# A change to a kernel

A Trainium2 kernel in raw Bass. Each change is traced through the code before it is run; then its result is given, and at the end why.

## The inputs

From the reference program:

~~~python
kernel_name = 'mk_decoder_postln_d2_seqx_r4_9e2a17'
~~~

The reference program's inputs, by name, type and shape:

~~~text
x: float32 [16, 128, 256]
ctx_512: float32 [16, 128, 128]
itok_BxS2xS_0_7: int32 [16, 128, 128]
L0_attn_w_attn: float32 [256, 768]
L0_attn_b_attn: float32 [768]
L0_attn_w_proj: float32 [256, 256]
L0_attn_b_proj: float32 [256]
L0_xattn_proj_in: float32 [8, 512, 256]
L0_xattn_proj_out: float32 [8, 256, 512]
L0_ffn_q_w: float32 [256, 256]
L0_ffn_k_w: float32 [256, 256]
L0_ffn_v_w: float32 [256, 256]
L0_ffn_out_w: float32 [256, 256]
L0_ffn_gate_w: float32 [256, 256]
L0_ffn_gate_b: float32 [256]
L0_ffn_scale_w: float32 [16, 16]
L0_ffn_n1_g: float32 [256]
L0_ffn_n1_b: float32 [256]
L0_ffn_n2_g: float32 [256]
L0_ffn_n2_b: float32 [256]
L0_ffn_moe_gate_w: float32 [256, 8]
L0_ffn_moe_gate_b: float32 [8]
L0_ffn_w1: float32 [8, 256, 512]
L0_ffn_b1: float32 [8, 512]
L0_ffn_ln_g: float32 [8, 512]
L0_ffn_ln_b: float32 [8, 512]
L0_ffn_w2: float32 [8, 512, 256]
L0_ffn_b2: float32 [8, 256]
L0_ffn_res_scale: float32 [8]
L1_attn_w_qkv: float32 [768, 256]
L1_attn_w_out: float32 [256, 256]
L1_attn_b_out: float32 [256]
L1_xattn_Wq: float32 [256, 256]
L1_xattn_bq: float32 [256]
L1_xattn_Wk: float32 [128, 256]
L1_xattn_bk: float32 [256]
L1_xattn_Wv: float32 [128, 256]
L1_xattn_bv: float32 [256]
L1_xattn_Wo: float32 [256, 256]
L1_xattn_bo: float32 [256]
L1_ffn_router_w: float32 [256, 8]
L1_ffn_w_gate: float32 [8, 256, 128]
L1_ffn_w_up: float32 [8, 256, 128]
L1_ffn_w_down: float32 [8, 128, 256]
L1_ffn_ws_gate: float32 [256, 256]
L1_ffn_ws_up: float32 [256, 256]
L1_ffn_ws_down: float32 [256, 256]
~~~

## The kernel

This version passes the check below. Parts that the changes do not touch are left out, as marked.

~~~python
from contextlib import ExitStack
import concourse.bass as bass
import concourse.mybir as mybir
import numpy as np
F32 = mybir.dt.float32
BF16 = mybir.dt.bfloat16
F32R = mybir.dt.float32r
I32 = mybir.dt.int32
U32 = mybir.dt.uint32
ALU = mybir.AluOpType
ACT = mybir.ActivationFunctionType
AX = mybir.AxisListType
P = 128
NB = 16
D = 256
KT = D // P
H = 16
DK = D // H
HP = 32
HG = P // HP
NG = H // HG
# ... lines 22 to 33 left out
CAUSAL, SCALED, ROTARY, CROSS = range(4)
# ... lines 35 to 40 left out
def wait(eng, sem, value):
    if isinstance(value, int) and value <= 0:
        return
    eng.wait_ge(sem, value)
def attention_steps(eng, stage, step):
    for b in range(3):
        step(at(stage, b), at(stage, b - 1) if b > 0 else None, at(stage, b - 2) if b > 1 else None)
    with eng.Fori(0, (NB - 4) // 2) as j:
        for u in range(2):
            step(*(At(stage, j * 2 + (3 + u - back), j + (3 + u - back) // 2, (3 + u - back) % 2) for back in range(3)))
    step(at(stage, NB - 1), at(stage, NB - 2), at(stage, NB - 3))
    step(None, at(stage, NB - 1), at(stage, NB - 2))
    step(None, None, at(stage, NB - 1))
def program(nc, t, out):
    ctx = ExitStack()
    with ctx:
        def sb(name, shape, dt=F32):
            return ctx.enter_context(nc.sbuf_tensor(name, shape, dt))
        def sem(name):
            return ctx.enter_context(nc.semaphore(name))
        def dram(name, shape, dt=F32):
            return nc.dram_tensor(name, shape, dt).ap()
        x1 = dram("x1_dram", [NB, P, D])
        x2 = dram("x2_dram", [NB, P, D])
        xr = dram("xr_dram", [NB, P, D])
        x3_rows = dram("x3_dram", [TOK, D])
        x3 = x3_rows.rearrange("(b p) d -> b p d", p=P)
        routed = dram("routed_dram", [SLOTS * P, ROW])
        x4 = dram("x4_dram", [NB, P, D])
        x5 = dram("x5_dram", [NB, P, D])
        X_IN = [t["x"], x2, x3, x4]
# ... lines 72 to 77 stand in the diff
        identb = sb("identb", [P, P], BF16)
        maskq = sb("maskq", [P, HG, P], BF16)
# ... lines 80 to 86 stand in the diff
        gatew = sb("gatew", [P, KT, D])
        bqkv = sb("bqkv", [P, 2, 3 * D])
        bout = sb("bout", [P, 4, D])
        scalew = sb("scalew", [P, D])
        gateb = sb("gateb", [P, D])
        n1g = sb("n1g", [P, D])
        n1b = sb("n1b", [P, D])
        w7r = sb("w7r", [P, KT, E])
        wlog = sb("wlog", [P, KT, E])
        blog = sb("blog", [P, E])
        n2g = sb("n2g", [P, D])
        n2b = sb("n2b", [P, D])
        ones = sb("ones", [P, P])
        lower = sb("lower", [P, P])
        ascend = sb("ascend", [P, E])
        descend = sb("descend", [P, E])
        iotas = sb("iotas", [P, E, NB])
        slotn = sb("slotn", [P, SLOTS, E])
        keepmask = sb("keepmask", [P, E, NB])
        loaded = sem("loaded_constants")
        init = sem("init")
        x_loaded = [sem(f"x_loaded_{i}") for i in range(2)]
        x_stored = [sem(f"x_stored_{i}") for i in range(2)]
        xT_made = sem("xT_made")
        qkv_made = sem("qkv_made")
        qkT_made = sem("qkT_made")
        s_made = sem("s_made")
        probsT_made = sem("probsT_made")
        av_made = sem("av_made")
        o_made = sem("o_made")
        attT_made = sem("attT_made")
# ... lines 118 to 128 stand in the diff
        rden_done = sem("rden_done")
        att_kept = sem("att_kept")
        res_done = sem("res_done")
        ln_step = sem("ln_step")
        ln_done = sem("ln_done")
        xb_done = sem("xb_done")
        rstd_done = sem("rstd_done")
        kdiag_cleared = sem("kdiag_cleared")
        passed = sem("passed")
        lin_step = sem("lin_step")
        tanh_done = sem("tanh_done")
        fac_done = sem("fac_done")
        gate_made = sem("gate_made")
        gz_done = sem("gz_done")
        gth_done = sem("gth_done")
        gated_done = sem("gated_done")
        gatedT_made = sem("gatedT_made")
        gatedT_kept = sem("gatedT_kept")
        n1_step = sem("n1_step")
        big_loaded = sem("big_loaded")
        e_loaded = [sem(f"e_loaded_{g}") for g in range(NGR)]
        e_ctx = sem("e_ctx")
        e_wloaded = sem("e_wloaded")
        e_stored = sem("e_stored")
        e_xT_made = sem("e_xT_made")
        e_gate_made = sem("e_gate_made")
# ... lines 155 to 226 left out
        start = ExitStack()
        maskf = start.enter_context(nc.sbuf_tensor("maskf", [P, P], F32))
        consts = [(ident, t["ident"]), (maskf, t["maskq"]), (cosb, t["cos"]), (sinb, t["sin"]), (wqkv, t["wqkv"]), (wo, t["wo"]), (gatew, t["gatew"]),
                  (wlog, t["wlog"]), (w7r, t["w7r"]), (ones, t["ones"]), (lower, t["lower"])]
        rows = [(bqkv[:, 0, :], t["b_qkv0"]), (bqkv[:, 1, :], t["b_qkv3"]), (bout[:, 0, :], t["b_o0"]),
                (bout[:, 2, :], t["b_o2"]), (bout[:, 3, :], t["b_o3"]), (scalew[:], t["scale_w"]),
                (gateb[:], t["gate_b"]), (n1g[:], t["n1_g"]), (n1b[:], t["n1_b"]),
                (n2g[:], t["n2_g"]), (n2b[:], t["n2_b"]), (blog[:], t["b_log"]), (descend[:], t["descend"]), (ascend[:], t["ascend"]),
                (iotas[:].rearrange("p e b -> p (e b)"), t["iotas"]), (slotn[:].rearrange("p s e -> p (s e)"), t["slotn"]),
                (keepmask[:].rearrange("p e b -> p (e b)"), t["keepmask"])]
        LOADED = 16 * (len(consts) + len(rows))
        with nc.Block() as block:
            @block.sync
            def _(sp):
                for dst, src in consts:
                    sp.dma_start(dst[:], src).then_inc(loaded, 16)
                for dst, src in rows:
                    sp.dma_start(dst, src.partition_broadcast(P)).then_inc(loaded, 16)
                sp.wait_ge(loaded, LOADED)
            @block.vector
            def _(dve):
                dve.wait_ge(loaded, LOADED)
                dve.tensor_copy(identb[:], ident[:])
                dve.tensor_copy(maskq[:], maskf[:].unsqueeze(1).broadcast_to([P, HG, P]))
            @block.gpsimd
# ... lines 252 to 264 stand in the diff
                                   (f_xres, 1), (f_xT_made, KT), (f_res, GB), (f_done, GB), (f_stored, 16), (f_xT_kept, 1), (f_wB_kept, 1),
                                   (f_silu, 1), (f_lo, 1), (f_hid, 3), (f_o_made, 2), (f_logit_made, 1), (f_wB_made, 1), (f_exp, 1)):
                    pool.sem_inc(s_, credit)
        start.close()
        def attention(stage, prefetch):
            scope = ExitStack()
            def sb(name, shape, dt=F32):
                return scope.enter_context(nc.sbuf_tensor(f"{name}_{stage}", shape, dt))
            x = [sb(f"x_{i}", [P, D]) for i in range(2)]
# ... lines 274 to 281 stand in the diff
            oT = sb("oT", [P, NG, P])
            rden = sb("rden", [P, H])
            att = sb("att", [P, D])
            attT = sb("attT", [P, KT, P])
            y = sb("y", [P, D])
            stats = sb("stats", [P, 6])
            mv = sb("mv", [P, 2])
            var = sb("var", [P, 1])
            rstd = sb("rstd", [P, 1])
            xo = [sb(f"xo_{i}", [P, D]) for i in range(2)]
            tmpa = sb("tmpa", [P, 2 * D])
            tmpb = sb("tmpb", [P, 2 * D])
            lin = sb("lin", [P, H])
            tanh_q = sb("tanh_q", [P, H])
            fac = sb("fac", [P, H])
            gz = sb("gz", [P, D])
            gth = sb("gth", [P, D])
            gated = sb("gated", [P, D])
            TL, TR = TB[:, 0:D], TB[:, D:2 * D]
            def attention_sp(sp, stage):
                src, dst = X_IN[stage], X_OUT[stage]
                def load(a):
                    wait(sp, xT_made, a.n - 1)
                    wait(sp, xb_done, a.n - 1)
                    sp.dma_start(x[a.p][:], src[bass.ds(a.b, 1)].rearrange("a p n -> (a p) n")).then_inc(x_loaded[a.p], 16)
                    if stage == CROSS:
# ... lines 308 to 312 left out
                    load(at(stage, b))
                with sp.Fori(0, (NB - 4) // 2) as j:
                    for u in range(2):
                        load(At(stage, j * 2 + (3 + u), j + 1 + u, 1 - u))
                        store(At(stage, j * 2 + u, j, u))
                load(at(stage, NB - 1))
                for b in range(NB - 4, NB):
                    store(at(stage, b))
                for i in range(2):
                    sp.wait_ge(x_stored[i], 16 * (NB // 2) * (stage + 1) + 16)
            def x_count(a, stage):
                return (a.half + 1) * (32 if stage == CROSS else 16) + 16 * (NB // 2) * stage
            def keep_kT(copy, r):
                rows = slice(HP * r, HP * (r + 1))
                return copy(kdiag[rows, :, r, :], QKB[rows, :].rearrange("p (g k) -> p g k", g=NG))
            def attention_pe(pe, stage):
                def transposes(dst, src_of, n, inc):
                    for k in range(n):
                        ins = pe.transpose(dst[:, k * P:(k + 1) * P], src_of(k), ident[:])
                    ins.then_inc(inc, 1)
                def step(a, c, l):
                    if l and stage == SCALED:
                        pe.wait_ge(attT_kept, l.n + 1)
                        wait(pe, res_done, l.n)
                        for k in range(KT):
                            ins = pe.matmul(TR, attT[:, k, :], gatew[:, k, :], start=k == 0, stop=k == KT - 1)
# ... lines 339 to 345 stand in the diff
                    if c:
                        probs_to_keys(c, 0)
                        probs_to_keys(c, 1)
                    if a:
                        pe.wait_ge(xT_kept, a.n + 1)
                        wait(pe, probs_kept, 4 * a.n - 1)
                        if stage == CROSS:
                            for k in range(KT):
                                pe.matmul(QKB[:, 0:D], xT[:, k, :], wqkv[:, stage, k, 0:D], start=k == 0, stop=k == KT - 1)
                            pe.matmul(QKB[:, D:2 * D], xT[:, KT, :], wqkv[:, stage, 0, D:2 * D], start=True, stop=True).then_inc(qkv_made, 1)
                            pe.matmul(VB[:, 0:D], xT[:, KT, :], wqkv[:, stage, 0, 2 * D:3 * D], start=True, stop=True).then_inc(qkv_made, 1)
                        else:
                            for k in range(KT):
                                ins = pe.matmul(QKB[:], xT[:, k, :], wqkv[:, stage, k, 0:2 * D], start=k == 0, stop=k == KT - 1)
                            ins.then_inc(qkv_made, 1)
                            for k in range(KT):
                                ins = pe.matmul(VB[:, 0:D], xT[:, k, :], wqkv[:, stage, k, 2 * D:3 * D], start=k == 0, stop=k == KT - 1)
                            ins.then_inc(qkv_made, 1)
                    if l and stage == SCALED:
                        pe.wait_ge(gated_done, l.b + 1)
                        transposes(TL, lambda k: gated[:, k * P:(k + 1) * P], KT, gatedT_made)
                    if c:
                        weighted_values(c, 0)
                        probs_to_keys(c, 2)
# ... lines 370 to 379 stand in the diff
                        if stage == SCALED:
                            pe.wait_ge(gatedT_kept, l.b + 1)
                        for k in range(KT):
                            ins = pe.matmul(TR, attT[:, k, :], wo[:, stage, k, :], start=k == 0, stop=k == KT - 1)
                        ins.then_inc(proj_made, 1)
                    if c:
                        weighted_values(c, 2)
                        weighted_values(c, 3)
                    if a:
                        scores(a, 0)
                        scores(a, 1)
                    if c:
                        pe.wait_ge(oT_kept, c.n + 1)
                        wait(pe, res_done, c.n)
                        transposes(TB, lambda k: oT[:, k, :], NG, o_made)
                    if a:
                        scores(a, 2)
                    if c:
                        pe.wait_ge(att_kept, c.n + 1)
                        transposes(TL, lambda k: att[:, k * P:(k + 1) * P], KT, attT_made)
                    if a:
# ... lines 401 to 407 stand in the diff
                        wait(pe, probs_kept, 4 * a.n + (0, -2, None, 1)[g])
# ... lines 409 to 415 stand in the diff
                    transposes(PTB[g % 2], lambda r: probs[g][:, r, :], HG, probsT_made)
                def weighted_values(c, g):
                    if g == 0:
                        wait(pe, oT_kept, c.n)
                        pe.wait_ge(v_kept, c.n + 1)
                    pe.wait_ge(probsT_kept, 4 * c.n + g + 1)
                    for r in range(HG):
                        ins = pe.matmul(OTB[HP * r:HP * (r + 1), g * P:(g + 1) * P], v[c.p][:, HG * g + r, :],
                                        probsT[g % 2][:, r, :], start=True, stop=True, skip_group_check=True)
                    ins.then_inc(av_made, 1)
                attention_steps(pe, stage, step)
            def attention_act(act, stage):
                def softmax_numerators(a, g):
                    act.wait_ge(max_kept, 4 * a.n + g + 1)
                    wait(act, probsT_made, 4 * a.n + g - 3)
                    for r in range(HG):
                        ins = act.activation(probs[g][:, r, :], SB[g][:, r * P:(r + 1) * P], ACT.Exp, bias=negmax[:, g, r:r + 1])
                    ins.then_inc(probs_kept, 1)
                def step(a, c, l):
                    if c:
                        softmax_numerators(c, 2)
                    if a:
                        act.wait_ge(xT_made, a.n + 1)
                        wait(act, qkv_made, 2 * a.n)
                        n = KT + 1 if stage == CROSS else KT
                        act.copy(xT[:, 0:n, :], VB[:, 0:n * P]).then_inc(xT_kept, 1)
                    if c:
                        softmax_numerators(c, 3)
                    if l and stage == SCALED:
                        act.wait_ge(gz_done, l.b + 1)
                        wait(act, gated_done, l.b)
                        act.activation(gth[:], gz[:], ACT.Tanh, scale=0.5).then_inc(gth_done, 1)
                        act.wait_ge(gatedT_made, l.b + 1)
                        act.mul(attT[:], TL, 0.5).then_inc(gatedT_kept, 1)
                    if a and stage == SCALED:
                        act.wait_ge(lin_step, 2 * a.b + 2)
# ... lines 452 to 463 stand in the diff
                        act.copy(oT[:], OTB[:]).then_inc(oT_kept, 1)
                    if a:
                        softmax_numerators(a, 0)
                        softmax_numerators(a, 1)
                    if c:
                        act.wait_ge(attT_made, c.n + 1)
                        wait(act, proj_made, c.n)
                        act.copy(attT[:], TL).then_inc(attT_kept, 1)
                act.wait_ge(kdiag_cleared, stage + 1)
                attention_steps(act, stage, step)
            def attention_dve(dve, stage):
                def step(a, c, l):
                    if l and stage == SCALED:
                        dve.wait_ge(gate_made, l.b + 1)
                        wait(dve, gth_done, l.b)
                        dve.tensor_tensor(gz[:], TR, gateb[:], ALU.add).then_inc(gz_done, 1)
                    if c:
                        keep_probs(c, 0)
                    if l and stage == SCALED:
                        dve.wait_ge(gth_done, l.b + 1)
                        wait(dve, gatedT_made, l.b)
                        dve.scalar_tensor_tensor(gated[:], gth[:], 1.0, att[:], ALU.add, ALU.mult).then_inc(gated_done, 1)
                    if c:
# ... lines 487 to 494 stand in the diff
                            dve.tensor_tensor(heads, made, bias, ALU.add).then_inc(qk_kept, 1)
                            keep_values(a)
                        if stage == SCALED:
# ... lines 498 to 509 stand in the diff
                            tb = tmpb[:].rearrange("p (h c d) -> p h c d", h=2 * H, c=2)
                            half = DK // 2
                            dve.tensor_tensor(tmpa[:].rearrange("p (h d) -> p h d", d=half), QKB[:].rearrange("p (h d) -> p h d", d=half),
                                              cosb[:].unsqueeze(1).broadcast_to([P, 4 * H, half]), ALU.mult).then_inc(rope_step, 1)
                            for i in range(2):
# ... lines 515 to 528 stand in the diff
                            keep_kT(dve.tensor_copy, r).then_inc(kT_kept[1], 1)
                    if l:
                        statistics(l)
                    if a:
                        row_max(a, 0)
                        row_max(a, 1)
                    if c:
                        dve.wait_ge(o_made, c.n + 1)
                        made = TB[:].rearrange("p (h d) -> p h d", h=H)
                        wait(dve, att_kept, c.n)
                        dve.reciprocal(rden[:], made[:, :, DK]).then_inc(rden_done, 1)
                        dve.wait_ge(rden_done, c.n + 1)
                        wait(dve, attT_made, c.n)
                        if stage == SCALED:
                            wait(dve, gated_done, c.b)
                        dve.tensor_tensor(att[:].rearrange("p (h d) -> p h d", h=H), made[:, :, 0:DK],
                                          rden[:].unsqueeze(2).broadcast_to([P, H, DK]), ALU.mult).then_inc(att_kept, 1)
                    if a:
                        row_max(a, 2)
                    if l:
                        normalise(l)
                    if a:
                        row_max(a, 3)
                def keep_values(a):
                    dve.wait_ge(qkv_made, 2 * a.n + 2)
                    wait(dve, av_made, 4 * a.n - 4)
                    made = VB[:, 0:D].rearrange("p (h d) -> p h d", h=H)
                    if stage == CAUSAL or stage == CROSS:
                        bias = bqkv[:, 0 if stage == CAUSAL else 1, 2 * D:3 * D].rearrange("p (h d) -> p h d", h=H)
                        dve.tensor_tensor(v[a.p][:, :, 0:DK], made, bias, ALU.add).then_inc(v_kept, 1)
                    else:
                        dve.tensor_copy(v[a.p][:, :, 0:DK], made).then_inc(v_kept, 1)
# ... lines 561 to 563 left out
                    dve.tensor_copy(probsT[g % 2][:].rearrange("p r q -> p (r q)"), PTB[g % 2][:]).then_inc(probsT_kept, 1)
                def row_max(a, g):
                    dve.wait_ge(s_made, 4 * a.n + g + 1)
                    dve.tensor_reduce(negmax[:, g, :], SB[g][:].rearrange("p (r k) -> p r k", r=HG),
                                      AX.X, ALU.max, negate=True).then_inc(max_kept, 1)
                def statistics(l):
                    dve.wait_ge(proj_made, l.n + 1)
                    dve.wait_ge(xb_done, l.n + 1)
                    wait(dve, ln_done, l.n)
                    dve.tensor_tensor(y[:], TR, xb[l.p][:], ALU.add).then_inc(res_done, 1)
                    dve.wait_ge(res_done, l.n + 1)
                    dve.bn_stats(stats[:], y[:]).then_inc(ln_step, 1)
                    dve.wait_ge(ln_step, 3 * l.n + 1)
                    dve.sem_inc(passed, 1)
                    dve.bn_aggr(mv[:], stats[:]).then_inc(ln_step, 1)
                    dve.wait_ge(ln_step, 3 * l.n + 2)
                    dve.tensor_scalar(var[:], mv[:, 1:2], EPS, None, ALU.add).then_inc(ln_step, 1)
                def normalise(l):
                    dve.wait_ge(rstd_done, l.n + 1)
                    stored = l.half * 16 + 16 * (NB // 2) * stage + 16
                    wait(dve, x_stored[l.p], stored)
                    if stage == SCALED:
                        dve.tensor_scalar(tmpb[:, 0:D], y[:], mv[:, 0:1], rstd[:], ALU.subtract, ALU.mult).then_inc(n1_step, 1)
                        dve.wait_ge(n1_step, 2 * l.b + 1)
                        dve.tensor_tensor(tmpb[:, D:2 * D], tmpb[:, 0:D], n1g[:], ALU.mult).then_inc(n1_step, 1)
                        dve.wait_ge(n1_step, 2 * l.b + 2)
# ... lines 590 to 596 stand in the diff
                def step(a, c, l):
                    if a:
                        pool.wait_ge(x_loaded[a.p], x_count(a, stage))
                        wait(pool, res_done, a.n - 1)
                        pool.tensor_tensor(xb[a.p][:], x[a.p][:], bout[:, stage, :], ALU.add).then_inc(xb_done, 1)
                    if l:
                        pool.wait_ge(ln_step, 3 * l.n + 3)
                        wait(pool, ln_done, l.n)
                        pool.tensor_tensor(rstd[:], var[:], minus_half[:, 0:1], ALU.pow).then_inc(rstd_done, 1)
                attention_steps(pool, stage, step)
            with nc.Block() as block:
                @block.sync
                def _(sp):
                    attention_sp(sp, stage)
                @block.tensor
                def _(pe):
                    attention_pe(pe, stage)
                @block.scalar
                def _(act):
                    for dst, src in prefetch:
                        act.dma_start(dst[:], src).then_inc(big_loaded, 16)
                    attention_act(act, stage)
                @block.vector
                def _(dve):
                    attention_dve(dve, stage)
                @block.gpsimd
# ... lines 623 to 628 left out
        def experts0():
            scope = ExitStack()
            def sb(name, shape, dt=F32):
                return scope.enter_context(nc.sbuf_tensor(name, shape, dt))
# ... lines 633 to 653 left out
            with nc.Block() as block:
# ... lines 655 to 675 left out
                def _(pool):
                    def split(e, i, last):
                        pool.wait_ge(e_o_made, last)
                        for k, (high, low) in enumerate(((wah, wal), (wbh, wbl))):
# ... lines 680 to 683 left out
                            pool.tensor_tensor(flat(low[i][:]), w_raw[:], flat(high[i][:].bitcast(F32)), ALU.subtract).then_inc(e_wlo, 1)
# ... lines 685 to 692 left out
                def _(pe):
                    def gates(m, i):
                        pe.wait_ge(e_masked, m + 1)
                        pe.wait_ge(e_gate_kept, m + 1)
                        pe.matmul(bank[6][:], ones[:], masked[i % 2][:], start=True, stop=True).then_inc(e_gate_made, 1)
                    def first(m, e, i):
# ... lines 699 to 702 left out
                        for c in range(HC):
                            z = bank[4 + c % 2]
# ... lines 705 to 711 left out
                    def second(m, i):
# ... lines 713 to 716 left out
                        for b in range(GB):
                            o = bank[2 * (i % 2) + b // 2][:, (b % 2) * D:(b % 2 + 1) * D]
# ... lines 719 to 724 left out
                    for g in range(NGR):
                        pe.wait_ge(e_loaded[g], 16)
                        for k in range(KT):
                            n = g * KT + k
                            wait(pe, e_xTl, n - 3)
                            for b in range(GB):
                                ins = pe.transpose(bank[n % 4][:, b * P:(b + 1) * P], acc[:, g * GB + b, k * P:(k + 1) * P], ident[:])
# ... lines 732 to 743 left out
                def _(act):
                    def keep_gates(m, i):
                        act.wait_ge(e_gate_made, m + (1 + GATE_C))
                        act.wait_ge(e_tmp, m * HC + (TMP_C - HC))
                        act.copy(gateB[i % 2][:], bank[6][:]).then_inc(e_gate_kept, 1)
                    for n in range(KT * NGR):
                        act.wait_ge(e_xT_made, n + 1)
                        act.copy(xTh[:, n % KT, cols(n // KT)], bank[n % 4][:]).then_inc(e_xTh, 1)
                    act.wait_ge(e_gate_made, 1 + GATE_C)
                    act.copy(gateB[0][:], bank[6][:]).then_inc(e_gate_kept, 1)
                    with act.Fori(0, E // 2) as j:
                        for i in range(STEP):
                            m = j * STEP + i
                            act.wait_ge(e_o_made, m + (O_C - 1))
                            for c in range(HC):
                                act.wait_ge(e_tmp, m * HC + (c + 1 + TMP_C))
                                act.copy(hidh[i % 2][:, c, :], hidden[c % 2][:]).then_inc(e_hi, 1)
                            keep_gates(m + 1, i + 1)
                @block.vector
                def _(dve):
# ... lines 764 to 768 left out
                    def gated(m, i, c):
                        dve.wait_ge(e_z_made, m * HC + (c + 1))
                        dve.wait_ge(e_lo, m * HC + (c - 1 + LO_C))
                        dve.scalar_tensor_tensor(hidden[c % 2][:], bank[4 + c % 2][:], 0.0, gateB[i % 2][:],
                                                 ALU.max, ALU.mult).then_inc(e_tmp, 1)
                    def low(m, i, c):
                        dve.wait_ge(e_hi, m * HC + (c + 1))
                        dve.tensor_tensor(hidl[i % 2][:, c, :], hidden[c % 2][:], hidh[i % 2][:, c, :].bitcast(F32), ALU.subtract).then_inc(e_lo, 1)
                    def add(m, i, h):
# ... lines 778 to 781 left out
                        dve.tensor_tensor(flat(acc[:, b:b + 2, :]), flat(acc[:, b:b + 2, :]), bank[2 * (i % 2) + h][:], ALU.add).then_inc(e_acc, 1)
                    for u in range(2):
                        dve.memset(number[u][:], float(u)).then_inc(e_number, 1)
                    for n in range(KT * NGR):
                        dve.wait_ge(e_xTh, n + 1)
                        dve.tensor_tensor(xTl[:, n % KT, cols(n // KT)], bank[n % 4][:], xTh[:, n % KT, cols(n // KT)].bitcast(F32),
                                          ALU.subtract).then_inc(e_xTl, 1)
# ... lines 789 to 828 left out
                    for b in range(NB):
                        dve.tensor_scalar(acc[:, b, :], acc[:, b, :], mvg[:, b, 0:1], rstdg[:, b:b + 1],
                                          ALU.subtract, ALU.mult).then_inc(e_done, 1)
            scope.close()
        def routing(posu, meta, se):
            scope = ExitStack()
            def sb(name, shape, dt=F32):
                return scope.enter_context(nc.sbuf_tensor(name, shape, dt))
# ... lines 837 to 840 left out
            with nc.Block() as block:
# ... lines 842 to 852 left out
                def _(pool):
# ... lines 854 to 857 left out
                    pool.dma_start(routed.rearrange("(s p) r -> p s r", p=P),
                                   fill[:].unsqueeze(1).broadcast_to([P, SLOTS, ROW])).then_inc(filled, 16)
# ... lines 860 to 864 left out
                def _(pe):
                    with pe.Fori(0, NGR // 2) as j:
                        for u in range(2):
                            pe.wait_ge(r_loaded[u], j * 16 + 16)
                            pe.wait_ge(r_xT_kept, j * 4 + (2 * u + 1))
                            for k in range(KT):
                                for b in range(GB):
                                    ins = pe.transpose(bank[2 * u + k][:, b * P:(b + 1) * P], xin[u][:, b, k * P:(k + 1) * P], ident[:])
# ... lines 873 to 875 left out
                            for b in range(GB):
                                for k in range(KT):
                                    ins = pe.matmul(bank[4 + u][:, b * E:(b + 1) * E], xinT[u][:, k, b * P:(b + 1) * P], wlog[:, k, :],
# ... lines 879 to 881 left out
                def _(act):
                    with act.Fori(0, NGR // 2) as j:
                        for u in range(2):
                            for k in range(KT):
                                act.wait_ge(r_xT_made, j * 4 + (2 * u + k + 1))
                                act.wait_ge(r_logit_made, j * 2 + (u + 1))
                                act.copy(xinT[u][:, k, :], bank[2 * u + k][:]).then_inc(r_xT_kept, 1)
                @block.vector
                def _(dve):
                    with dve.Fori(0, NGR // 2) as j:
                        for u in range(2):
                            dve.wait_ge(r_logit_made, j * 2 + (u + 3))
                            dve.tensor_tensor(lg[:, bass.ds((j * 2 + u) * GB, GB), :], bank[4 + u][:, 0:GB * E].rearrange("p (b e) -> p b e", b=GB),
                                              blog[:].unsqueeze(1).broadcast_to([P, GB, E]), ALU.add).then_inc(r_logit_kept, 1)
# ... lines 896 to 904 left out
            over = lambda a: a[:].unsqueeze(2).broadcast_to([P, NB, E])
            down = descend[:].unsqueeze(1).broadcast_to([P, NB, E])
            with nc.Block() as block:
                @block.vector
                def _(dve):
# ... lines 910 to 927 left out
                    link(dve.tensor_tensor(diff[:], v2[:], v1[:], ALU.subtract))
# ... lines 929 to 936 left out
                    link(dve.tensor_copy(flat(tot), bank[1][:, 0:E * NB]))
                    link(dve.tensor_tensor_scan(flat(upto), flat(keepmask), flat(tot), 0.0, ALU.mult, ALU.add))
                    link(dve.tensor_tensor(full[:], upto[:, :, NB - 1].unsqueeze(2).broadcast_to([P, E, NB]), iotas[:], ALU.is_gt))
                    link(dve.tensor_reduce(tiles[:], full[:], AX.X, ALU.add))
                    link(dve.tensor_tensor_scan(cum[:], ones[:, 0:E], tiles[:], 0.0, ALU.mult, ALU.add))
                    link(dve.tensor_tensor(base0[:], cum[:], tiles[:], ALU.subtract))
                    link(dve.tensor_scalar(base[:], base0[:], float(P), None, ALU.mult))
                    link(dve.tensor_tensor(flat(p1), bank[0][:, 0:E * NB], flat(upto), ALU.add))
                    link(dve.tensor_tensor(flat(p2), flat(p1), flat(tot), ALU.subtract))
                    link(dve.tensor_tensor(p3[:], p2[:], base[:].unsqueeze(2).broadcast_to([P, E, NB]), ALU.add))
# ... lines 947 to 949 left out
                    link(dve.tensor_tensor(started[:], slotn[:], cum[:].unsqueeze(1).broadcast_to([P, SLOTS, E]), ALU.is_ge))
                    link(dve.tensor_reduce(sef[:], started[:], AX.X, ALU.add))
                    link(dve.tensor_scalar(se[:], sef[:], float(E - 1), None, ALU.min))
# ... lines 953 to 957 left out
                def _(pe):
                    pe.wait_ge(r_step, R_ONEHOT)
                    pe.matmul(bank[0][:, 0:E * NB], lower[:], flat(onehot), start=True, stop=True).then_inc(r_rank, 1)
                    pe.matmul(bank[1][:, 0:E * NB], ones[:], flat(onehot), start=True, stop=True).then_inc(r_rank, 1)
            rowt = [sb(f"rowt_{i}", [P, ROW]) for i in range(2)]
            idx = [sb(f"idx_{i}", [P, 1], U32) for i in range(2)]
            with nc.Block() as block:
# ... lines 965 to 976 left out
                def _(dve):
                    def put(b, i):
                        dve.tensor_copy(rowt[i][:, 2 * D:ROW].unsqueeze(1), meta[:, bass.ds(b, 1), :]).then_inc(row_meta, 1)
# ... lines 980 to 999 left out
        def slots(se, wa, wb):
            scope = ExitStack()
            def sb(name, shape, dt=F32):
                return scope.enter_context(nc.sbuf_tensor(name, shape, dt))
# ... lines 1004 to 1019 left out
            HB, HTB, OB, XB = bank[0:2], bank[2:4], bank[4:6], bank[6]
# ... lines 1021 to 1030 left out
            with nc.Block() as block:
# ... lines 1032 to 1117 left out
                def _(act):
                    def step(x, a, c, d):
# ... lines 1120 to 1126 left out
                        if x:
# ... lines 1128 to 1130 left out
                            act.copy(xTt[:], XB[:, 0:D]).then_inc(t_xT_kept, 1)
                    steps(act, step)
                @block.vector
                def _(dve):
# ... lines 1135 to 1145 left out
                    def step(x, a, c, d):
# ... lines 1147 to 1152 left out
                        if d:
                            end = chain(t_end, d[0] * 6)
                            dve.wait_ge(t_rs2, d[0] + 1)
                            end(lambda: dve.tensor_scalar(nrm[:], res[:], mv2[:, 0:1], rs2[:], ALU.subtract, ALU.mult))
# ... lines 1157 to 1185 left out
                        if a:
# ... lines 1187 to 1189 left out
                            dve.tensor_scalar(hn[m % 2][:], hb[:], mvt[:, 0:1], rs1[:], ALU.subtract, ALU.mult).then_inc(t_hn, 1)
                        if c:
                            middle(lambda: dve.bn_stats(st2[:], res[:]))
                        if d:
# ... lines 1194 to 1196 left out
                            dve.tensor_scalar(z[m % 2][:], w3[:], mv3[:, 0:1], rs3[:], ALU.subtract, ALU.mult).then_inc(t_z, 1)
# ... lines 1198 to 1203 left out
        def experts1(w7g, w7u, w7d):
            scope = ExitStack()
            def sb(name, shape, dt=F32):
                return scope.enter_context(nc.sbuf_tensor("f_" + name, shape, dt))
# ... lines 1208 to 1228 left out
            over = lambda a: a[:].unsqueeze(2).broadcast_to([P, GB, E])
            up = ascend[:].unsqueeze(1).broadcast_to([P, GB, E])
            SHARED = UNITS - E
            GBANK, UBANK, WBANK, XBANK = bank[4], bank[5], bank[6], bank[7]
            with nc.Block() as block:
# ... lines 1234 to 1251 left out
                def _(pool):
                    for k in range(UNITS):
# ... lines 1254 to 1260 left out
                        for i, (raw, high, low) in enumerate(parts):
                            pool.wait_ge(f_whi, 3 * k + i + 1)
                            pool.tensor_tensor(low, raw, high.bitcast(F32), ALU.subtract).then_inc(f_wlo, 1)
# ... lines 1264 to 1272 left out
                def _(pe):
                    with pe.Fori(0, NGR) as g:
# ... lines 1275 to 1288 left out
                        def spread(k):
# ... lines 1290 to 1293 left out
                            for b in range(GB):
                                ins = pe.transpose(WBANK[:, b * P:(b + 1) * P], wts[:, b, e:e + 1].broadcast_to([P, P]), ident[:])
                            ins.then_inc(f_wB_made, 1)
                        def out_product(k):
# ... lines 1298 to 1301 left out
                            for b in range(GB):
                                o, w = bank[b][:, 0:D], slice(b * P, (b + 1) * P)
# ... lines 1304 to 1327 left out
                def _(act):
                    with act.Fori(0, NGR) as g:
                        for k in range(KT):
                            act.wait_ge(f_xT_made, g * KT + (k + 1 + KT))
                            act.wait_ge(f_o_made, g * UNITS + 2)
                            act.copy(xgT[:, k, :], XBANK[:]).then_inc(f_xT_kept, 1)
                        act.wait_ge(f_step, g * ROUTER + 3)
                        act.activation(es[:], sh[:], ACT.Exp).then_inc(f_exp, 1)
                        for k in range(UNITS):
# ... lines 1337 to 1339 left out
                            if k + 1 >= SHARED and k + 1 < UNITS:
                                act.wait_ge(f_wB_made, g * E + (k + 1 - SHARED + 2))
                                act.copy(wB[(k + 1) % 2][:], WBANK[:]).then_inc(f_wB_kept, 1)
                            act.wait_ge(f_hid, g * UNITS + (k + 4))
                            act.wait_ge(f_o_made, g * UNITS + (k + 1))
                            act.copy(hidh[k % 2][:], hid[k % 2][:]).then_inc(f_hi, 1)
                @block.vector
                def _(dve):
                    with dve.Fori(0, NGR) as g:
# ... lines 1349 to 1353 left out
                        def low(k):
                            dve.wait_ge(f_hi, g * UNITS + (k + 1))
                            dve.wait_ge(f_o_made, g * UNITS + (k + 1))
                            dve.tensor_tensor(hidl[k % 2][:], hid[k % 2][:], hidh[k % 2][:].bitcast(F32), ALU.subtract).then_inc(f_lo, 1)
                        for k in range(KT):
# ... lines 1359 to 1362 left out
                            dve.tensor_tensor(xTl[:, k, :], xgT[:, k, :], xTh[:, k, :].bitcast(F32), ALU.subtract).then_inc(f_split, 1)
# ... lines 1364 to 1366 left out
                        link(dve.tensor_tensor(sh[:], lg[:], over(mx), ALU.subtract))
# ... lines 1368 to 1403 left out
                        for b in range(GB):
                            dve.tensor_tensor(yg[:, b, :], bank[b][:, 0:D], xres[:, b, :], ALU.add).then_inc(f_res, 1)
# ... lines 1406 to 1417 left out
                        for b in range(GB):
                            dve.tensor_scalar(xog[:, b, :], yg[:, b, :], mvg[:, b, 0:1], rstdg[:, b:b + 1],
                                              ALU.subtract, ALU.mult).then_inc(f_done, 1)
            scope.close()
        attention(CAUSAL, [])
# ... lines 1423 to 1438 left out
def host_layout(inputs):
# ... lines 1440 to 1453 left out
    inv_freq = (1.0 / 10000.0 ** (np.arange(0, DK, 2, dtype=np.float32) / DK)).astype(np.float32)
# ... lines 1455 to 1463 left out
    par = np.concatenate([g["L0_ffn_ln_g"].reshape(E, HC, P).transpose(0, 2, 1), g["L0_ffn_ln_b"].reshape(E, HC, P).transpose(0, 2, 1),
                          np.broadcast_to(g["L0_ffn_res_scale"][:, None, None], (E, P, 1))], 2)
# ... lines 1466 to 1499 left out
~~~

## The check

Each version is built for the chip and then run in the instruction-level simulator with its race detector on. The run must end, and the outputs must be finite and agree with the reference within bounds. A version can fail by a data race, a semaphore race, a deadlock, NaN or inf, wrong values, a read of memory that it has not written, or a refusal by the build. The simulator fills memory that was never written with NaN and refuses most reads of bytes that still belong to an earlier tile.

## Change 1, to the kernel above

~~~diff
--- before.py
+++ after.py
@@ -72,6 +72,7 @@
         X_OUT = [x1, xr, x4, x5]
         bank = [ctx.enter_context(nc.psum_tensor(f"bank{i}", [P, 512], F32)) for i in range(8)]
         QKB, VB, OTB, TB = bank[0], bank[1], bank[2], bank[3]
+        QLB = bank[5]
         SB = [bank[4], bank[5], QKB, bank[4]]
         PTB = [bank[6], bank[7]]
         ident = sb("ident", [P, P])
@@ -80,7 +81,6 @@
         minus_half = sb("minus_half", [P, NB])
         cosb = sb("cosb", [P, DK // 2])
         sinb = sb("sinb", [P, 2, DK // 2])
-        qk = sb("qk", [P, 2, H, HP])
         v = [sb(f"v_{i}", [P, H, HP]) for i in range(2)]
         wqkv = sb("wqkv", [P, 4, KT, 3 * D])
         wo = sb("wo", [P, 4, KT, D])
@@ -118,11 +118,13 @@
         proj_made = sem("proj_made")
         xT_kept = sem("xT_kept")
         probs_kept = sem("probs_kept")
+        high_kept = sem("high_kept")
         qT_kept = sem("qT_kept")
         kT_kept = [sem(f"kT_kept_{i}") for i in range(2)]
         oT_kept = sem("oT_kept")
         attT_kept = sem("attT_kept")
         qk_kept = sem("qk_kept")
+        low_kept = sem("low_kept")
         v_kept = sem("v_kept")
         max_kept = sem("max_kept")
         probsT_kept = sem("probsT_kept")
@@ -252,13 +254,12 @@
             def _(pool):
                 pool.memset(minus_half[:], -0.5).then_inc(init, 1)
                 pool.memset(bout[:, 1, :], 0.0).then_inc(init, 1)
-                pool.memset(qk[:], 0.0).then_inc(init, 1)
                 for i in range(2):
                     pool.memset(v[i][:], 0.0).then_inc(init, 1)
-                pool.wait_ge(init, 5)
+                pool.wait_ge(init, 4)
                 for i in range(2):
                     pool.memset(v[i][:, :, DK:DK + 1], 1.0).then_inc(init, 1)
-                pool.wait_ge(init, 7)
+                pool.wait_ge(init, 6)
                 for s_, credit in ((x_stored[0], 16), (x_stored[1], 16), (t_y, 14), (e_o_made, 2), (e_gate_made, 2), (e_gate_kept, 1),
                                    (e_tmp, 2), (e_lo, 2), (e_acc, 8), (e_wlo, 2),
                                    (r_xT_kept, 1), (r_logit_kept, 1), (r_logit_made, 2),
@@ -274,8 +275,10 @@
             cx = [sb(f"cx_{i}", [P, P]) for i in range(2)]
             xb = [sb(f"xb_{i}", [P, D]) for i in range(2)]
             xT = sb("xT", [P, KT + 1, P])
-            qT = sb("qT", [P, NG, P])
-            kdiag = sb("kdiag", [P, NG, HG, P])
+            qk = sb("qk", [P, 2, H, DK])
+            kparts, qhigh, qlow = (sb(n, [P, H, 2, DK], F32R) for n in ("kparts", "qhigh", "qlow"))
+            qhT, qlT = (sb(n, [P, NG, P], F32R) for n in ("qhT", "qlT"))
+            kdiag = sb("kdiag", [P, NG, HG, P], F32R)
             negmax = sb("negmax", [P, NG, HG])
             probs = [sb(f"probs_{g}", [P, HG, P]) for g in range(NG)]
             probsT = [sb(f"probsT_{i}", [P, HG, P]) for i in range(2)]
@@ -339,7 +342,7 @@
                         ins.then_inc(gate_made, 1)
                     if a:
                         pe.wait_ge(x_loaded[a.p], x_count(a, stage))
-                        wait(pe, qT_kept, a.n)
+                        wait(pe, qT_kept, 2 * a.n)
                         if stage == CROSS:
                             pe.transpose(VB[:, KT * P:(KT + 1) * P], cx[a.p][:], ident[:])
                         transposes(VB, lambda k: x[a.p][:, k * P:(k + 1) * P], KT, xT_made)
@@ -370,10 +373,14 @@
                         weighted_values(c, 1)
                         probs_to_keys(c, 3)
                     if a:
-                        pe.wait_ge(qk_kept, a.n + 1)
-                        transposes(QKB, lambda g: qk[:, 1, HG * g:HG * (g + 1), :], NG, qkT_made)
+                        def heads(q):
+                            return lambda g: q[:, HG * g:HG * (g + 1)].bitcast(F32).rearrange("p h a d -> p (h a d)")
+                        pe.wait_ge(low_kept, 2 * a.n + 1)
+                        transposes(QKB, heads(kparts), NG, qkT_made)
                         pe.wait_ge(v_kept, a.n + 1)
-                        transposes(VB, lambda g: qk[:, 0, HG * g:HG * (g + 1), :], NG, qkT_made)
+                        transposes(VB, heads(qhigh), NG, qkT_made)
+                        pe.wait_ge(low_kept, 2 * a.n + 2)
+                        transposes(QLB, heads(qlow), NG, qkT_made)
                     if l:
                         pe.wait_ge(attT_kept, l.n + 1)
                         wait(pe, res_done, l.n)
@@ -401,7 +408,7 @@
                         scores(a, 3)
                 def scores(a, g):
                     if g == 0:
-                        pe.wait_ge(qT_kept, a.n + 1)
+                        pe.wait_ge(qT_kept, 2 * a.n + 2)
                         for i in range(2):
                             pe.wait_ge(kT_kept[i], 2 * a.n + 2)
                     if g != 2:
@@ -409,7 +416,8 @@
                     s = SB[g]
                     if stage == CAUSAL:
                         pe.matmul(s[:], identb[:], maskq[:], start=True, stop=False)
-                    pe.matmul(s[:], qT[:, g, :], kdiag[:, g], start=stage != CAUSAL, stop=True).then_inc(s_made, 1)
+                    pe.matmul(s[:], qhT[:, g, :], kdiag[:, g], start=stage != CAUSAL, stop=False)
+                    pe.matmul(s[:], qlT[:, g, :], kdiag[:, g], start=False, stop=True).then_inc(s_made, 1)
                 def probs_to_keys(c, g):
                     pe.wait_ge(probs_kept, 4 * c.n + g + 1)
                     wait(pe, probsT_kept, 4 * c.n + g - 1)
@@ -452,12 +460,18 @@
                         wait(act, fac_done, a.b)
                         act.activation(tanh_q[:], lin[:], ACT.Tanh, scale=0.5).then_inc(tanh_done, 1)
                     if a:
-                        act.wait_ge(qkT_made, 2 * a.n + 1)
+                        act.wait_ge(qk_kept, a.n + 1)
+                        wait(act, qkT_made, 3 * a.n)
+                        act.copy(kparts[:, :, 0, :], qk[:, 1]).then_inc(high_kept, 1)
+                        act.copy(qhigh[:], qk[:, 0].unsqueeze(2).broadcast_to([P, H, 2, DK])).then_inc(high_kept, 1)
+                        act.wait_ge(qkT_made, 3 * a.n + 1)
                         wait(act, s_made, 4 * a.n)
                         for r in range(HG // 2):
                             keep_kT(act.copy, r).then_inc(kT_kept[0], 1)
-                        act.wait_ge(qkT_made, 2 * a.n + 2)
-                        act.mul(qT[:], VB[:], float(DK) ** -0.5).then_inc(qT_kept, 1)
+                        act.wait_ge(qkT_made, 3 * a.n + 2)
+                        act.mul(qhT[:], VB[:], float(DK) ** -0.5).then_inc(qT_kept, 1)
+                        act.wait_ge(qkT_made, 3 * a.n + 3)
+                        act.mul(qlT[:], QLB[:], float(DK) ** -0.5).then_inc(qT_kept, 1)
                     if c:
                         act.wait_ge(av_made, 4 * c.n + 4)
                         wait(act, o_made, c.n)
@@ -487,8 +501,8 @@
                         keep_probs(c, 1)
                     if a:
                         dve.wait_ge(qkv_made, 2 * a.n + 1)
-                        wait(dve, qkT_made, 2 * a.n)
-                        heads = qk[:, :, :, 0:DK]
+                        wait(dve, low_kept, 2 * a.n)
+                        heads = qk[:]
                         made = QKB[:].rearrange("p (a h d) -> p a h d", a=2, h=H)
                         if stage == CAUSAL or stage == CROSS:
                             bias = bqkv[:, 0 if stage == CAUSAL else 1, 0:2 * D].rearrange("p (a h d) -> p a h d", a=2, h=H)
@@ -498,12 +512,12 @@
                             dve.tensor_tensor(tmpa[:, 0:D], QKB[:, 0:D], scalew[:], ALU.mult).then_inc(lin_step, 1)
                             dve.wait_ge(lin_step, 2 * a.b + 1)
                             dve.tensor_reduce(lin[:], tmpa[:, 0:D].rearrange("p (h d) -> p h d", h=H), AX.X, ALU.add).then_inc(lin_step, 1)
-                            dve.tensor_copy(qk[:, 1, :, 0:DK], QKB[:, D:2 * D].rearrange("p (h d) -> p h d", h=H))
+                            dve.tensor_copy(qk[:, 1], QKB[:, D:2 * D].rearrange("p (h d) -> p h d", h=H))
                             keep_values(a)
                             dve.wait_ge(tanh_done, a.b + 1)
                             dve.tensor_scalar(fac[:], tanh_q[:], 1.0, None, ALU.add).then_inc(fac_done, 1)
                             dve.wait_ge(fac_done, a.b + 1)
-                            dve.tensor_tensor(qk[:, 0, :, 0:DK], QKB[:, 0:D].rearrange("p (h d) -> p h d", h=H),
+                            dve.tensor_tensor(qk[:, 0], QKB[:, 0:D].rearrange("p (h d) -> p h d", h=H),
                                               fac[:].unsqueeze(2).broadcast_to([P, H, DK]), ALU.mult).then_inc(qk_kept, 1)
                         if stage == ROTARY:
                             made4 = QKB[:].rearrange("p (h c d) -> p h c d", h=2 * H, c=2)
@@ -515,14 +529,21 @@
                                 dve.tensor_tensor(tb[:, :, i, :], made4[:, :, 1 - i, :],
                                                   sinb[:, i, :].unsqueeze(1).broadcast_to([P, 2 * H, half]), ALU.mult).then_inc(rope_step, 1)
                             dve.wait_ge(rope_step, 3 * a.b + 3)
-                            dve.tensor_tensor(qk[:].rearrange("p a h d -> p (a h) d")[:, :, 0:DK], tmpa[:].rearrange("p (h d) -> p h d", d=DK),
+                            dve.tensor_tensor(qk[:].rearrange("p a h d -> p (a h) d"), tmpa[:].rearrange("p (h d) -> p h d", d=DK),
                                               tmpb[:].rearrange("p (h d) -> p h d", d=DK), ALU.add).then_inc(qk_kept, 1)
                             keep_values(a)
+                    if a:
+                        dve.wait_ge(high_kept, 2 * a.n + 1)
+                        wait(dve, qkT_made, 3 * a.n)
+                        dve.tensor_tensor(kparts[:, :, 1, :], qk[:, 1], kparts[:, :, 0, :].bitcast(F32), ALU.subtract).then_inc(low_kept, 1)
+                        dve.wait_ge(high_kept, 2 * a.n + 2)
+                        dve.tensor_tensor(qlow[:], qk[:, 0].unsqueeze(2).broadcast_to([P, H, 2, DK]), qhigh[:].bitcast(F32),
+                                          ALU.subtract).then_inc(low_kept, 1)
                     if c:
                         keep_probs(c, 2)
                         keep_probs(c, 3)
                     if a:
-                        dve.wait_ge(qkT_made, 2 * a.n + 1)
+                        dve.wait_ge(qkT_made, 3 * a.n + 1)
                         wait(dve, s_made, 4 * a.n)
                         dve.sem_inc(passed, 1)
                         for r in range(HG // 2, HG):
@@ -590,7 +611,7 @@
                         dve.tensor_tensor(xo[l.p][:], tmpb[:, D:2 * D], n1b[:], ALU.add).then_inc(ln_done, 1)
                     else:
                         dve.tensor_scalar(xo[l.p][:], y[:], mv[:, 0:1], rstd[:], ALU.subtract, ALU.mult).then_inc(ln_done, 1)
-                dve.memset(kdiag[:].rearrange("p g r k -> p (g r k)"), 0.0).then_inc(kdiag_cleared, 1)
+                dve.memset(kdiag[:].bitcast(F32).rearrange("p g r k -> p (g r k)"), 0.0).then_inc(kdiag_cleared, 1)
                 dve.wait_ge(kdiag_cleared, stage + 1)
                 attention_steps(dve, stage, step)
             def attention_pool(pool, stage):
~~~

### Trace

1. The diff in order.
- `QLB = bank[5]` names a second use of the bank that `SB[1]` holds.
- The global `qk` [P,2,H,HP] goes; its memset goes too, so the init waits become 4 and 6.
- Semaphores `high_kept` and `low_kept` appear.
- The attention scope gains `qk` [P,2,H,DK], F32R `kparts`, `qhigh`, `qlow` [P,H,2,DK], and `qhT`, `qlT` in place of `qT`; `kdiag` becomes F32R.
- PE: `qT_kept` is counted two per step; three transpose groups go into QKB, VB and QLB; the score is two matmuls.
- ACT: two rounding copies with `high_kept`, then two scaled copies with `qT_kept`; `qkT_made` is counted three per step.
- DVE: `qk` writes lose the padding; two subtractions with `low_kept`; the `kdiag` memset goes through a F32 view.

2. Init count. The Pool increments are `minus_half`, `bout`, and two `v` memsets: 4. Two more for the ones column make 6. Both constants agree. The zero padding of the old `qk` is no longer needed, because `[P,H,2,DK]` has 2*16 = 32 values per head, all written.

3. Layout. `heads(q)` takes four heads, [P,4,2,16], flattened to 128 columns, so head r lands on partitions 32r to 32r+31. `keep_kT` takes rows 32r to 32r+31 of QKB and puts them in `kdiag[rows, :, r, :]`. For one head the product is qhigh·khigh + qhigh·klow, plus qlow·khigh + qlow·klow. This is the whole product. The scale 16^-0.5 = 0.25 is a power of two, so it does not disturb the rounded parts. Shapes and arithmetic agree.

4. Score group. For CAUSAL the mask matmul has `start=True`, then the two products have `start=False`, and only the last has `stop=True`. Otherwise the qhT product starts. All write the same 512 columns of one bank. By the Trainium skill's page on PSUM, the first matmul clears the bits and the later ones accumulate; the flags fit that.

5. Does bank 5 have another live user when `transposes(QLB, heads(qlow), ...)` writes it? The previous block's group 1 scores were there, read by `row_max(a, 1)` and the exponent. PE in the same step has passed `wait(pe, probs_kept, 4 * a.n - 1)`, which for n=1 is 3, so groups 0, 1 and 2 of block 0 are read. Later `scores(a, 1)` overwrites bank 5; `scores(a, 0)` before it waits `qT_kept, 2 * a.n + 2`, which the read of QLB raises. That closes bank 5 both ways.

6. VB and QKB. The qhigh transposes overwrite VB after `v_kept, a.n + 1`; the next block's x transposes wait `qT_kept, 2 * a.n`, so VB has been read. QKB is overwritten after `low_kept` 2n+1, which stands behind `high_kept` 2n+1 and `qk_kept` n+1, so the DVE reads of QKB are over. Group 2 scores reuse QKB after both `kT_kept` waits. All ordered.

7. Reuse of the new SBUF buffers. ACT writes `kparts` and `qhigh` for block n after `wait(act, qkT_made, 3 * a.n)`, all three groups of the block before. DVE has the same wait before `kparts` low, and its `qlow` write follows it. `qk` is rewritten after `wait(dve, low_kept, 2 * a.n)`; the ACT reads of `qk` lie before `high_kept` 2n, which DVE waited on before its second subtraction. `qhT` and `qlT` are rewritten after `qkT_made` 3n+2 and 3n+3; PE raised those after issuing the earlier scores. ACT also has `wait(act, s_made, 4 * a.n)` ahead of them, so the old scores have completed.

8. Now reads after writes, one producer at a time. `kparts`: ACT writes the high half and raises `high_kept` to 2n+1. DVE waits 2n+1, writes the low half and raises `low_kept` to 2n+1. PE waits `low_kept, 2 * a.n + 1` and transposes. Both halves are covered.

9. `qhigh`: ACT's second copy, `act.copy(qhigh[:], ...).then_inc(high_kept, 1)`, raises `high_kept` to 2n+2. Who waits for that before PE reads `qhigh`? The PE lines are `pe.wait_ge(low_kept, 2 * a.n + 1)`, the kparts transposes, `pe.wait_ge(v_kept, a.n + 1)`, then `transposes(VB, heads(qhigh), ...)`. PE never waits on `high_kept` itself.

10. Could either wait carry it? For n=0: `low_kept` = 1 is raised by the kparts subtraction, which follows only `dve.wait_ge(high_kept, 1)`. The value 1 is reached by the kparts copy alone. `v_kept` = 1 comes from `keep_values(a)`, which DVE issues before it waits on `high_kept` at all. The first thing ordered behind `high_kept` = 2 is the qlow subtraction, raising `low_kept` to 2, and PE waits for that only after the qhigh transposes. So no chain leads from the qhigh copy to its read.

11. A middle trip, n=5: PE needs `low_kept` 11 and `v_kept` 6; the copy of qhigh finishes at `high_kept` 12. Again `low_kept` 11 follows only `high_kept` 11. For n=15 the numbers are 31 and 16 against 32. The hole is on every trip and in all four stages.

12. Would another path order it by accident? `xT_kept` and the `probs_kept` waits on PE precede these ACT copies in ACT's order. The v_kept wait is the last one before the read. The Trainium skill's overview states that the engines run in parallel and synchronize only through semaphores, so ACT issuing the copy early orders nothing for PE. In time, the qhigh copy (512 elements) runs while DVE does the 256-element subtraction and PE the four kparts transposes, so the data may well have landed; the values could then be right, but the access pair remains unordered.

13. Remaining places. The qlow transposes wait `low_kept` 2n+2: covered. Deadlock: DVE waits `high_kept`, ACT waits `qk_kept` (raised by DVE earlier) and `qkT_made` 3n from the previous block; ACT's work before it needs, among others, `max_kept`, `qkv_made` and older PE counts; no cycle. Space: the scope gains 2+2+2 KiB for the parts, 2 KiB net for qhT/qlT and 2 KiB for `qk`, while 4 KiB leaves the globals; the total cannot be formed from the printed lines. The memset through `bitcast(F32)` into an F32R buffer writes zeros; the Trainium skill does not say whether a builder check objects.

14. Weighing. The certain fault is the unordered pair: the ACT write of `qhigh` and the PE read, with no wait at `high_kept` 2n+2 between. It exists from block 0 of the first stage. A read of unwritten `qhigh` in block 0 is possible only if the copy lags badly, and a build refusal over F32R is a smaller possibility. The forecast is a data race on `qhigh`.

Verdict before the run: it fails with a data race (chance of passing: 6 in 100).

### Result

The version failed with a data race.

~~~text
RaceCondition: Single-core race (core 0)
READ(qhigh_0) without proper synchronization with prior op WRITE(qhigh_0) which is Activation instruction #3, but this READ is only synchronized with Activation instructions through #2.
Prior Instruction I-886 : ACT TensorCopy out=[dt.float32r@qhigh_0_set:[[512, 128], [1, 512]]] in=[dt.float32@qk_0_set:[[512, 128], [16, 16], [0, 2], [1, 16]]]  update:S[high_kept]++1
Current Instruction I-217 :  PE Matmult wait:S[v_kept]>=1 out=[dt.float32@bank1_set:[[512, 128], [1, 128]]] in=[dt.float32@ident_set:[[128, 128], [1, 128]], dt.float32@qhigh_0_set:[[512, 128], [1, 128]]] start_tensor_calc=True stop_tensor_calc=True is_transpose=True tile_size=(128, 128) tile_position=(0, 0) 
~~~

## Trying a fix

Steps 9 to 11 found this fault: the PE transpose I-217, held only by v_kept>=1, reads qhigh_0 knowing ACT through instruction #2, while the write I-886 is #3 and raises high_kept. PE must wait for high_kept at 2 * a.n + 2 before that transpose.

~~~diff
--- before.py
+++ after.py
@@ -379,4 +379,5 @@
                         transposes(QKB, heads(kparts), NG, qkT_made)
                         pe.wait_ge(v_kept, a.n + 1)
+                        pe.wait_ge(high_kept, 2 * a.n + 2)
                         transposes(VB, heads(qhigh), NG, qkT_made)
                         pe.wait_ge(low_kept, 2 * a.n + 2)
~~~

ACT raises high_kept twice per block, so 2 * a.n + 2 counts exactly the qhigh copy of this block. That copy needs only qk_kept and the previous block's qkT_made, so the new wait closes no cycle. The next block's increments follow qkT_made 3 * a.n + 3, behind this wait. Other pairs on kparts, qlow, qhT, qlT and bank 5 trace as ordered; a hidden race or a value bound missed by the rounded products remains a smaller risk. Chance of passing: 88 in 100.

The patched version passed the check.

The run confirms that the wait closes the pair, and the check reported no second failure; the patched version was not run on a chip. It cures the fault, giving up only PE's freedom to transpose before the copy ends. Moving `pe.wait_ge(low_kept, 2 * a.n + 2)` up would also order it, later. "held only by v_kept>=1" omits the `low_kept` wait; "needs only qk_kept" omits ACT's earlier waits, such as `max_kept`.

## Why change 1 failed

The Trainium skill's overview gives the rule: engines run in parallel, synchronize only through semaphores, and unsynchronized access to the same memory is a real hazard. Before the change PE transposed `qk` behind `qk_kept` n+1, raised by DVE, the engine that wrote each block's values into it; Pool had only zeroed it at the start. The copy moved the data to a buffer with another writer. A chip could therefore transpose an earlier or partly written `qhigh` (not run).

The trace in hindsight. The forecast was right. Step 10 decided it: it followed each PE wait back to its producer. Step 11's values recount, and so do step 13's sizes: 2 KiB each for the three parts, 2 KiB for the new `qk`, 4 KiB for the old one.

Step 13 left open whether the builder objects to the F32R memset view and what the space total is, since lines were left out. The failing version reached the race detector, and the patched version, with that memset and those sizes, was built and ran; both doubts close for the build. The read of unwritten `qhigh` in step 14 was not reported.

To carry over. When one engine fills two buffers with successive increments of one semaphore and another engine reads them, trace the waits before each read back to the increment of that very buffer or to one ordered behind it; a wait chained only to the first increment does not cover the second write.
